# A change to a kernel

A Trainium2 kernel in raw Bass. Each change is traced through the code before it is run; then its result is given, and at the end why.

## The inputs

The reference program's inputs, by name, type and shape:

~~~text
x: float32 [4, 256, 128]
ctx_1024: float32 [4, 256, 128]
L0_attn_Wq: float32 [128, 128]
L0_attn_Wk: float32 [128, 128]
L0_attn_Wv: float32 [128, 128]
L0_attn_Wo: float32 [128, 128]
L0_xattn_W_kv: float32 [128, 256]
L0_xattn_W_q: float32 [128, 128]
L0_xattn_W_proj: float32 [128, 128]
L0_xattn_b_proj: float32 [128]
L0_ffn_gate_w: float32 [128, 8]
L0_ffn_w1: float32 [8, 128, 512]
L0_ffn_b1: float32 [8, 512]
L0_ffn_w2: float32 [8, 512, 128]
L0_ffn_b2: float32 [8, 128]
~~~

## The kernel

This version passes the check below.

~~~python
from contextlib import ExitStack
import concourse.bass as bass
from concourse import mybir
ALU = mybir.AluOpType
ACT = mybir.ActivationFunctionType
AX_X = mybir.AxisListType.X
F32 = mybir.dt.float32
BF16 = mybir.dt.bfloat16
U32 = mybir.dt.uint32
NB, S, D = 4, 256, 128
P = 128
NT = S // P
NH, HD = 16, 8
NG, GH = 4, 4
NE, TOPK, FF = 8, 2, 512
NC = FF // P
NPART = 3
ROWS = 96
MAXROW = 96
VW = 32
SCALE = float(HD) ** -0.5
EPS = 1e-5
MASKED = -2.0 ** 100
LAG = 6
NJOB = 2 * NB
GRP_UNITS = (3, 4)
def plan():
    before, after_a, after_b = {}, {}, {}
    def put(where, n, *step):
        where.setdefault(n, []).append(step)
    start = [("ln_stats", 0, 0), ("ln_apply", 0, 0), ("ln_turn", 0, 0), ("ln_stats", 0, 1), ("init_stack", 0, 0),
             ("ln_apply", 0, 1), ("constants", 0, 0), ("qk_self", 0, 0), ("ln_turn", 0, 1), ("stack_write", 0, 0),
             ("ln_stats", 0, 2), ("ln_stats", 0, 3),
             ("stack_read", 0, 0), ("init_v", 0, 0), ("v_self", 0, 0), ("qk_self", 0, 1),
             ("ln_apply", 0, 2), ("ln_apply", 0, 3), ("ln_turn", 0, 2), ("ln_turn", 0, 3), ("init_stack", 0, 1),
             ("stack_write", 0, 1), ("stack_read", 0, 1), ("init_v", 0, 1)]
    for b in (2, 3):
        n = 4 * b - 8
        put(after_b, n + 1, "qk_self", 0, b)
        put(after_b, n + 3, "init_stack", 0, b)
        put(after_b, n + 4, "stack_write", 0, b)
        put(after_b, n + 5, "stack_read", 0, b)
        put(after_b, n + 6, "init_v", 0, b)
    for b in range(1, NB):
        put(after_b, 4 * b, "v_self", 0, b)
    for j in range(NJOB):
        s, b = divmod(j, NB)
        n = 4 * j
        put(after_a, n + 4, "max_rows", s, b)
        m = n + LAG + 5
        put(after_a, m, "o_turn", s, b)
        put(after_b, m, "o_back", s, b)
        put(after_a, m + 1, "o_proj", s, b)
        put(after_a, m + 1, "ln_stats", s + 1, b)
        put(after_b, m + 1, "ln_apply", s + 1, b)
        put(after_a, m + 2, "ln_turn", s + 1, b)
        if s == 0:
            put(after_b, m - 2, "ctx_turn", 1, b)
            put(after_a, m - 1, "k_cross", 1, b)
            put(after_b, m + 1, "stack_write_k", 1, b)
            put(after_b, m + 1, "v_cross", 1, b)
            put(after_a, m + 2, "stack_read_k", 1, b)
            put(after_b, m + 2, "q_cross", 1, b)
            put(after_b, m + 2, "stack_write", 1, b)
            put(after_b, m + 3, "stack_read", 1, b)
        else:
            put(after_b, m + 2, "route_mean", 2, b)
            put(after_a, m + 3, "route", 2, b)
            put(after_b, m + 3, "route_pick", 2, b)
    ffn = [("moe_up", 0), ("moe_up", 1), ("moe_down", 0)]
    for n in range(2, 2 * NB):
        ffn += [("moe_up", n), ("moe_down", n - 1)]
        if n % 2 == 0:
            ffn.append(("moe_out", n - 1))
    ffn += [("moe_down", 2 * NB - 1), ("moe_out", 2 * NB - 1)]
    for n, k in ((LAG + 32, 3), (LAG + 33, 2), (LAG + 34, 3), (LAG + 35, 3)):
        for f in ffn[:k]:
            put(after_b, n, f[0], f[1] % 2, f[1] // 2)
        del ffn[:k]
    order = list(start)
    for n in range(NJOB * NG + LAG + 6):
        halves = [[], []]
        for kind, m in (("scores_max", n), ("scores_exp", n - LAG)):
            if 0 <= m < NJOB * NG:
                s, b = divmod(m // NG, NB)
                for u in range(GRP_UNITS[s]):
                    halves[u // 2].append((u, (kind, s, b, m % NG, u)))
        for half, extra in zip(range(2), (after_a, after_b)):
            order += [step for _, step in sorted(halves[half])]
            m = n - LAG - 1
            if 0 <= m < NJOB * NG:
                order.append(("values", *divmod(m // NG, NB), m % NG, half))
            order += extra.get(n, [])
    order += [(f[0], f[1] % 2, f[1] // 2) for f in ffn]
    uses = {"ln_turn": 1, "qk_self": 2, "v_self": 1, "ctx_turn": 1, "k_cross": 1, "v_cross": 1, "q_cross": 1,
            "max_rows": 1, "o_turn": 2, "o_back": 1, "o_proj": 1, "route": 1}
    count, total, steps = [0, 0], 0, []
    a_unit = b_unit = 0
    norms = {}
    for kind, s, b, *g in order:
        misc = []
        for _ in range(uses.get(kind, 0)):
            bank = total % 2
            count[bank] += 1
            misc.append((bank, count[bank]))
            total += 1
        st = dict(kind=kind, s=s, b=b, g=g[0] if g else 0, u=g[1] if g else 0, misc=misc, unit=0, norm=norms.get(kind, 0))
        if kind == "scores_max":
            st["unit"] = a_unit
            a_unit += 1
        if kind == "scores_exp":
            st["unit"] = b_unit
            b_unit += 1
        norms[kind] = norms.get(kind, 0) + 1
        steps.append(st)
    return steps, a_unit, b_unit
def a_units_until(job):
    return sum(NG * GRP_UNITS[j // NB] for j in range(job + 1))
def b_units_until(group):
    return sum(GRP_UNITS[n // (NG * NB)] for n in range(group + 1))
def build(nc, x, ctx_in, w_self, w_cross, b_proj, rope, gate_w, w1_biases, w2, out):
    steps, a_total, b_total = plan()
    use = {(st["kind"], st["s"], st["b"]): st["misc"] for st in steps if st["misc"]}
    scratch_q = nc.dram_tensor("scratch_q", [2, NB, NPART, P, S], BF16).ap()
    scratch_k = nc.dram_tensor("scratch_k", [2, NB, NPART, P, S], BF16).ap()
    with ExitStack() as ctx:
        def sb(name, shape, dt=F32):
            return ctx.enter_context(nc.sbuf_tensor(name, shape, dt))
        def sem(name):
            return ctx.enter_context(nc.semaphore(name))
        def sems(name, n=NB):
            return [sem(f"{name}{i}") for i in range(n)]
        res = sb("res", [P, NB, NT, D])
        ctx_tok = sb("ctx_tok", [P, NB, NT, D])
        wS = sb("wS", [P, 6, D])
        wC = sb("wC", [P, 4, D])
        gate_sb = sb("gate_sb", [P, NE])
        rope_sb = sb("rope_sb", [P, 2, S])
        bproj = sb("bproj", [P, D])
        ident = sb("ident", [P, P])
        ident16 = sb("ident16", [P, P], BF16)
        mask16 = sb("mask16", [P, GH, P], BF16)
        mask16T = sb("mask16T", [P, GH, P], BF16)
        ones = sb("ones", [P, P])
        neg_half = sb("neg_half", [P, NT])
        euler = sb("euler", [P, NE])
        stats = sb("stats", [P, NB, NT, 6])
        mv = sb("mv", [P, NB, NT, 2])
        rstd = sb("rstd", [P, NB, NT])
        xn = sb("xn", [P, NB, NT, D])
        xnT = sb("xnT", [P, NB, S])
        ctxT = sb("ctxT", [P, NB, S])
        rot = sb("rot", [P, 2, 2, 2, S])
        kc = sb("kc", [P, 2, S])
        parts = sb("parts", [P, NB, 2, NPART, S], BF16)
        stackQ = sb("stackQ", [MAXROW + 2, NB, NH, S], BF16)
        stackK = sb("stackK", [MAXROW + 2, NB, NH, S], BF16)
        V = sb("V", [P, NB, NT, NH, VW])
        negmax = sb("negmax", [P, NB, NT * NH])
        maxT = sb("maxT", [NT * NH, NB, 2, P], BF16)
        E = sb("E", [P, 3, GH, NT, S])
        oT = sb("oT", [P, 2, NG, S])
        rden = sb("rden", [P, 2, NT, NH])
        oN = sb("oN", [P, 2, NT, D])
        oNT = sb("oNT", [P, 2, S])
        seqsum = sb("seqsum", [P, NB, 1])
        small = sb("small", [P, NB, 8, NE])
        top_i = sb("top_i", [P, NB, NE], U32)
        b2row = sb("b2row", [1, NB, TOPK, D])
        NW = 4
        w1s = sb("w1s", [P, NW, FF + NC])
        w2s = sb("w2s", [P, NW, NC, D])
        hid = sb("hid", [P, 2, NC, S])
        psA = ctx.enter_context(nc.psum_tensor("psA", [P, 2, 512], F32))
        psB = ctx.enter_context(nc.psum_tensor("psB", [P, 2, 512], F32))
        psV = ctx.enter_context(nc.psum_tensor("psV", [P, 2, 512], F32))
        psM = ctx.enter_context(nc.psum_tensor("psM", [P, 2, 512], F32))
        x_in, ctx_loaded = sems("x_in"), sem("ctx_loaded")
        wS_in, wC_in, rope_in = sem("wS_in"), sem("wC_in"), sem("rope_in")
        gate_in, bproj_in = sem("gate_in"), sem("bproj_in")
        ident_set, consts, stack_init, v_init = sem("ident_set"), sem("consts"), sems("stack_init"), sem("v_init")
        misc_full, misc_taken = sems("misc_full", 2), sems("misc_taken", 2)
        var_ready, rstd_ready, xn_ready = sem("var_ready"), sem("rstd_ready"), sem("xn_ready")
        parts_self, parts_k, parts_q = sems("parts_self"), sems("parts_k"), sems("parts_q")
        scr_q, scr_k = sems("scr_q"), sems("scr_k")
        q_in, k_in, maxrow_in = sems("q_in"), sems("k_in"), sems("maxrow_in")
        a_full, a_taken = sem("a_full"), sem("a_taken")
        b_full, b_taken = sem("b_full"), sem("b_taken")
        v_full, v_taken = sem("v_full"), sem("v_taken")
        oN_ready = sem("oN_ready")
        probs_ready = sem("probs_ready")
        seqrep, bias_added = sem("seqrep"), sem("bias_added")
        chosen, weights_ready = sem("chosen"), sem("weights_ready")
        b2_in, b2_scaled = sems("b2_in"), sem("b2_scaled")
        w1_in, w2_in, w2_scaled = sems("w1_in", NW), sems("w2_in", NW), sem("w2_scaled")
        up_full, gelu_done, down_done = sem("up_full"), sem("gelu_done"), sem("down_done")
        y_taken = sem("y_taken")
        stored = sem("stored")
        dve_own, pool_own, act_own = sem("dve_own"), sem("pool_own"), sem("act_own")
        block = ctx.enter_context(nc.Block())
        @block.sync
        def _(sp):
            for b in range(NB):
                sp.dma_start(res[:, b], x[b].rearrange("(t p) d -> p t d", p=P)).then_inc(x_in[b], 16)
                if b == 0:
                    sp.dma_start(wS[:, :, :], w_self).then_inc(wS_in, 16)
                    sp.dma_start(rope_sb[:, :, :], rope).then_inc(rope_in, 16)
            sp.dma_start(ctx_tok[:, :, :, :],
                         ctx_in.rearrange("b (t p) d -> p (b t) d", p=P)).then_inc(ctx_loaded, 16)
            sp.dma_start(wC[:, :, :], w_cross).then_inc(wC_in, 16)
            sp.dma_start(gate_sb[:, :], gate_w).then_inc(gate_in, 16)
            sp.dma_start(bproj[:, :], b_proj.partition_broadcast(P)).then_inc(bproj_in, 16)
            def write_parts(s, b, which, scratch, done):
                sp.dma_start(scratch[s, b].rearrange("i p t -> p i t"),
                             parts[:, b, which]).then_inc(done, 16)
            def read_q(s, b):
                sp.wait_ge(scr_q[b], 16 * (s + 1))
                for i in range(NPART):
                    r = i * NPART * HD
                    src = scratch_q[s, b, i]
                    thrice = bass.AP(src.tensor, src.offset, [[0, NPART], [NH * S, HD], [1, NH * S]])
                    sp.dma_start(stackQ[r:r + NPART * HD, b], thrice).then_inc(q_in[b], 16)
            def read_k(s, b):
                sp.wait_ge(scr_k[b], 16 * (s + 1))
                for i in range(NPART):
                    r = i * NPART * HD
                    sp.dma_start(stackK[r:r + NPART * HD, b],
                                 scratch_k[s, b].rearrange("i (d h) t -> (i d) h t", h=NH)).then_inc(k_in[b], 16)
            expert = 0
            for st in steps:
                kind, s, b = st["kind"], st["s"], st["b"]
                if kind == "stack_write" and s == 0:
                    sp.wait_ge(parts_self[b], 1)
                    write_parts(s, b, 1, scratch_k, scr_k[b])
                    write_parts(s, b, 0, scratch_q, scr_q[b])
                if kind == "stack_read" and s == 0:
                    sp.wait_ge(stack_init[b], 2)
                    read_k(s, b)
                    read_q(s, b)
                if kind == "stack_write_k":
                    sp.wait_ge(parts_k[b], 1)
                    write_parts(s, b, 1, scratch_k, scr_k[b])
                if kind == "stack_read_k":
                    sp.wait_ge(b_full, b_units_until(NG * (b + 1) - 1))
                    read_k(s, b)
                if kind == "stack_write" and s == 1:
                    sp.wait_ge(parts_q[b], 1)
                    write_parts(s, b, 0, scratch_q, scr_q[b])
                if kind == "stack_read" and s == 1:
                    read_q(s, b)
                if kind == "max_rows":
                    sp.wait_ge(misc_taken[st["misc"][0][0]], st["misc"][0][1])
                    for i in range(2):
                        for t in range(NT):
                            sp.dma_start(stackQ[MAXROW + i:MAXROW + i + 1, b, :, t * P:(t + 1) * P],
                                         maxT[t * NH:(t + 1) * NH, b, i, :]).then_inc(maxrow_in[b], 16)
                if kind == "route_pick":
                    sp.wait_ge(chosen, b + 1)
                    for k in range(TOPK):
                        n = b * TOPK + k
                        e = sp.value_load(top_i[0:1, b, k:k + 1], min_val=0, max_val=NE - 1)
                        if n >= NW:
                            sp.wait_ge(down_done, n - NW + 1)
                        sp.dma_start(w1s[:, n % NW, :],
                                     w1_biases[bass.ds(e, 1), 0:P].rearrange("e p f -> p (e f)")).then_inc(w1_in[n % NW], 16)
                        sp.dma_start(w2s[:, n % NW, :, :],
                                     w2[bass.ds(e, 1), 0:FF].rearrange("e (c p) d -> p (e c) d", p=P)).then_inc(w2_in[n % NW], 16)
                        sp.dma_start(b2row[:, b, k, :],
                                     w2[bass.ds(e, 1), FF:FF + 1].rearrange("e o d -> (e o) d")).then_inc(b2_in[b], 16)
                if kind == "moe_out":
                    sp.wait_ge(y_taken, b + 1)
                    sp.dma_start(out[b].rearrange("(t p) d -> p t d", p=P), res[:, b]).then_inc(stored, 16)
            sp.wait_ge(stored, 16 * NB)
        @block.gpsimd
        def _(pool):
            own = [0]
            def then(ins):
                own[0] += 1
                ins.then_inc(pool_own, 1)
                pool.wait_ge(pool_own, own[0])
            def split(src, dst, ready):
                then(pool.tensor_copy(dst[:, :, 0], src))
                then(pool.tensor_tensor(src, src, dst[:, :, 0], ALU.subtract))
                then(pool.tensor_copy(dst[:, :, 1], src))
                pool.tensor_tensor(dst[:, :, 2], src, dst[:, :, 1], ALU.subtract).then_inc(ready, 1)
            def constants():
                pool.memset(ones[:, :], 1.0).then_inc(consts, 1)
                pool.memset(euler[:, :], 2.718281828459045).then_inc(consts, 1)
                then(pool.memset(ident16[:, :], 0.0))
                pool.affine_select(out=ident16[:, :], in_=ident16[:, :], compare_op=ALU.not_equal, fill=1.0, base=0,
                                   pattern=[[-1, P]], channel_multiplier=1).then_inc(consts, 1)
                for m, sign in ((mask16, 1), (mask16T, -1)):
                    then(pool.memset(m[:, :, :], 0.0))
                    pool.affine_select(out=m[:, :, :], in_=m[:, :, :], compare_op=ALU.is_ge, fill=MASKED, base=0,
                                       pattern=[[0, GH], [-sign, P]], channel_multiplier=sign).then_inc(consts, 1)
            then(pool.memset(neg_half[:, :], -0.5))
            then(pool.memset(ident[:, :], 0.0))
            pool.affine_select(out=ident[:, :], in_=ident[:, :], compare_op=ALU.not_equal, fill=1.0, base=0,
                               pattern=[[-1, P]], channel_multiplier=1).then_inc(ident_set, 1)
            def init_v(b):
                then(pool.memset(V[:, b], 0.0))
                pool.memset(V[:, b, :, :, HD:HD + 1], 1.0).then_inc(v_init, 1)
                pool.wait_ge(v_init, b + 1)
            def init_stack(b):
                pool.memset(stackQ[0:ROWS, b].bitcast(F32), 0.0).then_inc(stack_init[b], 1)
                pool.memset(stackK[:, b].bitcast(F32), ONES16).then_inc(stack_init[b], 1)
            def rsqrt_var(n, b):
                pool.wait_ge(var_ready, n + 1)
                then(pool.tensor_scalar(rstd[:, b, :], mv[:, b, :, 1], EPS, None, ALU.add))
                pool.tensor_tensor(rstd[:, b, :], rstd[:, b, :], neg_half[:, :], ALU.pow).then_inc(rstd_ready, 1)
                pool.wait_ge(rstd_ready, n + 1)
            for st in steps:
                kind, s, b, misc, unit = st["kind"], st["s"], st["b"], st["misc"], st["unit"]
                if kind == "ln_stats":
                    rsqrt_var(st["norm"], b)
                if kind == "constants":
                    constants()
                if kind == "init_v":
                    init_v(b)
                if kind == "init_stack":
                    init_stack(b)
                if kind == "qk_self" and b >= 1:
                    for bank, k in misc:
                        pool.wait_ge(misc_taken[bank], k)
                    cs, sn = rot[:, b % 2, 0], rot[:, b % 2, 1]
                    then(pool.tensor_tensor(cs, cs, sn, ALU.add))
                    split(cs, parts[:, b], parts_self[b])
                if kind == "q_cross":
                    if b == 0:
                        pool.wait_ge(bproj_in, 16)
                    pool.wait_ge(xn_ready, NB + b + 1)
                    pool.tensor_tensor(res[:, b], res[:, b],
                                       bproj[:, :].rearrange("p (o d) -> p o d", o=1).to_broadcast([P, NT, D]),
                                       ALU.add).then_inc(bias_added, 1)
                if kind == "k_cross":
                    bank, k = misc[0]
                    pool.wait_ge(misc_taken[bank], k)
                    kk = kc[:, b % 2:b % 2 + 1]
                    split(kk, parts[:, b, 1:2], parts_k[b])
                if kind == "route":
                    bank, k = misc[0]
                    pool.wait_ge(misc_taken[bank], k)
                    pool.tensor_tensor(small[:, b, 1], euler[:, :], small[:, b, 0], ALU.pow).then_inc(probs_ready, 1)
                if kind == "moe_up" and s == 0:
                    pool.wait_ge(weights_ready, b + 1)
                    pool.wait_ge(b2_in[b], 16 * TOPK)
                    for k in range(TOPK):
                        pool.tensor_scalar(b2row[:, b, k], b2row[:, b, k], small[0:1, b, 6, k:k + 1], None,
                                           ALU.mult).then_inc(b2_scaled, 1)
        @block.vector
        def _(dve):
            own = [0]
            def then(ins):
                own[0] += 1
                ins.then_inc(dve_own, 1)
                dve.wait_ge(dve_own, own[0])
            def split(src, dst, ready):
                then(dve.tensor_copy(dst[:, :, 0], src))
                then(dve.tensor_tensor(src, src, dst[:, :, 0], ALU.subtract))
                then(dve.tensor_copy(dst[:, :, 1], src))
                dve.tensor_tensor(dst[:, :, 2], src, dst[:, :, 1], ALU.subtract).then_inc(ready, 1)
            for st in steps:
                kind, s, b, g, misc, unit = st["kind"], st["s"], st["b"], st["g"], st["misc"], st["unit"]
                job = s * NB + b
                if kind == "ln_stats":
                    if s == 0:
                        dve.wait_ge(x_in[b], 16)
                    for t in range(NT):
                        last = dve.bn_stats(stats[:, b, t, :], res[:, b, t, :])
                        if t == NT - 1:
                            then(last)
                    for t in range(NT):
                        last = dve.bn_aggr(mv[:, b, t, :], stats[:, b, t, :])
                    last.then_inc(var_ready, 1)
                if kind == "ln_apply":
                    dve.wait_ge(rstd_ready, st["norm"] + 1)
                    for t in range(NT):
                        last = dve.tensor_scalar(xn[:, b, t, :], res[:, b, t, :], mv[:, b, t, 0:1], rstd[:, b, t:t + 1],
                                                 ALU.subtract, ALU.mult)
                    last.then_inc(xn_ready, 1)
                if kind == "qk_self":
                    if b == 0:
                        dve.wait_ge(rope_in, 16)
                    if b == 3:
                        dve.wait_ge(parts_self[b - 2], 1)
                    for i, (bank, k) in enumerate(misc):
                        dve.wait_ge(misc_full[bank], k)
                        table = rope_sb[:, i:i + 1, :].to_broadcast([P, 2, S])
                        dve.tensor_tensor(rot[:, b % 2, i], psM[:, bank].rearrange("p (a t) -> p a t", a=2), table,
                                          ALU.mult).then_inc(misc_taken[bank], 1)
                    if b == 0:
                        for bank, k in misc:
                            dve.wait_ge(misc_taken[bank], k)
                        cs = rot[:, b % 2, 0]
                        then(dve.tensor_tensor(cs, cs, rot[:, b % 2, 1], ALU.add))
                        split(cs, parts[:, b], parts_self[b])
                if kind == "q_cross":
                    bank, k = misc[0]
                    dve.wait_ge(misc_full[bank], k)
                    qq, dst = rot[:, b % 2, 0, 0], parts[:, b, 0]
                    then(dve.tensor_copy(dst[:, 0], psM[:, bank, 0:S]))
                    dve.tensor_tensor(qq, psM[:, bank, 0:S], dst[:, 0], ALU.subtract).then_inc(misc_taken[bank], 1)
                    dve.wait_ge(misc_taken[bank], k)
                    then(dve.tensor_copy(dst[:, 1], qq))
                    dve.tensor_tensor(dst[:, 2], qq, dst[:, 1], ALU.subtract).then_inc(parts_q[b], 1)
                if kind == "scores_max":
                    u, bank = st["u"], unit % 2
                    dve.wait_ge(a_full, unit + 1)
                    if s == 0 and u == 0:
                        cols, nh = g * GH, GH
                    elif s == 0:
                        cols, nh = NH + g * GH + 2 * (u - 1), 2
                    else:
                        cols, nh = (u // 2) * NH + g * GH + 2 * (u % 2), 2
                    dve.tensor_reduce(negmax[:, b, cols:cols + nh], psA[:, bank].rearrange("p (h k) -> p h k", h=nh),
                                      AX_X, ALU.max, negate=True).then_inc(a_taken, 1)
                if kind == "max_rows":
                    bank, k = misc[0]
                    dve.wait_ge(misc_full[bank], k)
                    if s == 1:
                        dve.wait_ge(maxrow_in[b], 64)
                    m = psM[0:NT * NH, bank, 0:P]
                    then(dve.tensor_copy(maxT[:, b, 0, :], m))
                    dve.tensor_tensor(maxT[:, b, 1, :], m, maxT[:, b, 0, :], ALU.subtract).then_inc(misc_taken[bank], 1)
                if kind == "o_turn":
                    for t, (bank, k) in enumerate(misc):
                        dve.wait_ge(misc_full[bank], k)
                        o = psM[:, bank].rearrange("p (h c) -> p h c", c=VW)
                        then(dve.reciprocal(rden[:, job % 2, t, :], o[:, :, HD]))
                        r = rden[:, job % 2, t, :].rearrange("p (h o) -> p h o", o=1).to_broadcast([P, NH, HD])
                        dve.tensor_tensor(oN[:, job % 2, t, :].rearrange("p (h c) -> p h c", c=HD), o[:, :, 0:HD], r,
                                          ALU.mult).then_inc(misc_taken[bank], 1)
                if kind == "o_proj":
                    bank, k = misc[0]
                    dve.wait_ge(misc_full[bank], k)
                    if s == 1:
                        dve.wait_ge(bias_added, b + 1)
                    y = psM[:, bank, 0:S].rearrange("p (t d) -> p t d", t=NT)
                    dve.tensor_tensor(res[:, b], res[:, b], y, ALU.add).then_inc(misc_taken[bank], 1)
                    dve.wait_ge(misc_taken[bank], k)
                if kind == "route_mean":
                    turned = use[("ln_turn", 2, b)][0]
                    dve.wait_ge(misc_taken[turned[0]], turned[1])
                    dve.tensor_scalar(xn[:, b, 0, :], ones[:, :], seqsum[:, b, 0:1], 1.0 / S, ALU.mult,
                                      ALU.mult).then_inc(seqrep, 1)
                if kind == "route":
                    bank, k = misc[0]
                    dve.wait_ge(misc_full[bank], k)
                    v = small[:, b]
                    then(dve.tensor_reduce(v[:, 3, 0:1], psM[:, bank, 0:NE], AX_X, ALU.max))
                    dve.tensor_scalar(v[:, 0], psM[:, bank, 0:NE], v[:, 3, 0:1], None,
                                      ALU.subtract).then_inc(misc_taken[bank], 1)
                if kind == "route_pick":
                    v = small[:, b]
                    dve.wait_ge(probs_ready, b + 1)
                    then(dve.max(v[:, 4], v[:, 1]))
                    dve.max_index(top_i[:, b, :], v[:, 4], v[:, 1]).then_inc(chosen, 1)
                    then(dve.tensor_tensor(v[:, 5, 0:1], v[:, 4, 0:1], v[:, 4, 1:2], ALU.add))
                    then(dve.reciprocal(v[:, 5, 1:2], v[:, 5, 0:1]))
                    dve.tensor_scalar(v[:, 6, 0:TOPK], v[:, 4, 0:TOPK], v[:, 5, 1:2], None,
                                      ALU.mult).then_inc(weights_ready, 1)
                    dve.wait_ge(weights_ready, b + 1)
                if kind == "moe_up":
                    n = b * TOPK + s
                    dve.wait_ge(w2_in[n % NW], 16 * (n // NW + 1))
                    dve.tensor_scalar(w2s[:, n % NW], w2s[:, n % NW], small[:, b, 6, s:s + 1], None,
                                      ALU.mult).then_inc(w2_scaled, 1)
                if kind == "moe_out":
                    dve.wait_ge(down_done, TOPK * (b + 1))
                    dve.tensor_tensor(res[:, b], res[:, b], psV[:, b % 2, 0:S].rearrange("p (t d) -> p t d", t=NT),
                                      ALU.add).then_inc(y_taken, 1)
        @block.scalar
        def _(act):
            for st in steps:
                kind, s, b, g, misc, unit = st["kind"], st["s"], st["b"], st["g"], st["misc"], st["unit"]
                job = s * NB + b
                if kind == "ln_turn":
                    bank, k = misc[0]
                    act.wait_ge(misc_full[bank], k)
                    if s < 2:
                        act.activation(xnT[:, b, :], psM[:, bank, 0:S], ACT.Copy).then_inc(misc_taken[bank], 1)
                    else:
                        act.activation(xnT[:, b, :], psM[:, bank, 0:S], ACT.Copy,
                                       accum_out=seqsum[:, b, 0:1]).then_inc(misc_taken[bank], 1)
                if kind == "ctx_turn":
                    bank, k = misc[0]
                    act.wait_ge(misc_full[bank], k)
                    act.activation(ctxT[:, b, :], psM[:, bank, 0:S], ACT.Copy).then_inc(misc_taken[bank], 1)
                if kind in ("v_self", "v_cross"):
                    bank, k = misc[0]
                    act.wait_ge(misc_full[bank], k)
                    if kind == "v_self":
                        act.wait_ge(v_init, b + 1)
                    else:
                        act.wait_ge(v_full, NG * (b + 1))
                    act.activation(V[:, b, :, :, 0:HD],
                                   psM[:, bank, 0:S].rearrange("p (t h d) -> p t h d", t=NT, h=NH),
                                   ACT.Copy).then_inc(misc_taken[bank], 1)
                if kind == "k_cross":
                    bank, k = misc[0]
                    act.wait_ge(misc_full[bank], k)
                    if b >= 2:
                        act.wait_ge(parts_k[b - 2], 1)
                    act.activation(kc[:, b % 2], psM[:, bank, 0:S], ACT.Copy).then_inc(misc_taken[bank], 1)
                if kind == "scores_exp":
                    grp = job * NG + g
                    u, bank = st["u"], unit % 2
                    if grp >= 3 and u == 0:
                        act.wait_ge(v_full, grp - 2)
                    act.wait_ge(b_full, unit + 1)
                    if s == 0 and u < 2:
                        dst = E[:, grp % 3, 2 * u:2 * u + 2, 0, :]
                    elif s == 0:
                        dst = E[:, grp % 3, :, 1, P:S]
                    else:
                        dst = E[:, grp % 3, 2 * (u % 2):2 * (u % 2) + 2, u // 2, :]
                    act.activation(dst, psB[:, bank].rearrange("p (h q) -> p h q", h=dst.shape[1]), ACT.Exp,
                                   scale=SCALE).then_inc(b_taken, 1)
                if kind == "values" and st["u"] == 1:
                    grp = job * NG + g
                    act.wait_ge(v_full, grp + 1)
                    if g == 0 and job >= 2:
                        for bank, k in use[("o_turn", *divmod(job - 2, NB))]:
                            act.wait_ge(misc_full[bank], k)
                    act.activation(oT[:, job % 2, g, :], psV[:, grp % 2, 0:S], ACT.Copy).then_inc(v_taken, 1)
                if kind == "o_back":
                    bank, k = misc[0]
                    act.wait_ge(misc_full[bank], k)
                    act.activation(oNT[:, job % 2, :], psM[:, bank, 0:S], ACT.Copy).then_inc(misc_taken[bank], 1)
                if kind == "moe_up":
                    n = b * TOPK + s
                    if n >= 2:
                        act.wait_ge(down_done, n - 1)
                    ps = (psA, psB)[n % 2]
                    act.wait_ge(w1_in[n % NW], 16 * (n // NW + 1))
                    for c in range(NC):
                        if c % 2 == 0:
                            act.wait_ge(up_full, 2 * n + c // 2 + 1)
                        act.activation(hid[:, n % 2, c, :], ps[:, c // 2, (c % 2) * S:(c % 2 + 1) * S], ACT.Gelu,
                                       bias=w1s[:, n % NW, FF + c:FF + c + 1]).then_inc(gelu_done, 1)
        @block.tensor
        def _(pe):
            def misc_free(bank, k):
                if k > 1:
                    pe.wait_ge(misc_taken[bank], k - 1)
            def taken(kind, s, b):
                for bank, k in use[(kind, s, b)]:
                    pe.wait_ge(misc_taken[bank], k)
            def turn(src, bank):
                for t in range(NT):
                    last = pe.transpose(psM[:, bank, t * P:(t + 1) * P], src[:, t, :], ident[:, :])
                return last
            for st in steps:
                kind, s, b, g, misc, unit = st["kind"], st["s"], st["b"], st["g"], st["misc"], st["unit"]
                job = s * NB + b
                for bank, k in misc[:1]:
                    misc_free(bank, k)
                bank, k = misc[0] if misc else (0, 0)
                if kind == "ln_turn":
                    if s == 0 and b == 0:
                        pe.wait_ge(ident_set, 1)
                    pe.wait_ge(xn_ready, st["norm"] + 1)
                    turn(xn[:, b], bank).then_inc(misc_full[bank], 1)
                if kind == "qk_self":
                    if b == 0:
                        pe.wait_ge(wS_in, 16)
                    taken("ln_turn", 0, b)
                    for i, (bank, k) in enumerate(misc):
                        misc_free(bank, k)
                        for a in range(2):
                            last = pe.matmul(psM[:, bank, a * S:(a + 1) * S], wS[:, 2 * i + a, :], xnT[:, b, :],
                                             start=True, stop=True)
                        last.then_inc(misc_full[bank], 1)
                if kind == "v_self":
                    for t in range(NT):
                        last = pe.matmul(psM[:, bank, t * P:(t + 1) * P], xnT[:, b, t * P:(t + 1) * P], wS[:, 4, :],
                                         start=True, stop=True)
                    last.then_inc(misc_full[bank], 1)
                if kind == "ctx_turn":
                    if b == 0:
                        pe.wait_ge(ctx_loaded, 16)
                    turn(ctx_tok[:, b], bank).then_inc(misc_full[bank], 1)
                if kind == "k_cross":
                    if b == 0:
                        pe.wait_ge(wC_in, 16)
                    taken("ctx_turn", 1, b)
                    pe.matmul(psM[:, bank, 0:S], wC[:, 1, :], ctxT[:, b, :], start=True,
                              stop=True).then_inc(misc_full[bank], 1)
                if kind == "v_cross":
                    for t in range(NT):
                        last = pe.matmul(psM[:, bank, t * P:(t + 1) * P], ctxT[:, b, t * P:(t + 1) * P], wC[:, 2, :],
                                         start=True, stop=True)
                    last.then_inc(misc_full[bank], 1)
                if kind == "q_cross":
                    taken("ln_turn", 1, b)
                    pe.matmul(psM[:, bank, 0:S], wC[:, 0, :], xnT[:, b, :], start=True,
                              stop=True).then_inc(misc_full[bank], 1)
                if kind == "scores_max":
                    u, bank = st["u"], unit % 2
                    if unit == 0:
                        pe.wait_ge(consts, 5)
                    if g == 0 and u == 0:
                        pe.wait_ge(q_in[b], 16 * NPART * (s + 1))
                        pe.wait_ge(k_in[b], 16 * NPART * (s + 1))
                    if unit >= 2:
                        pe.wait_ge(a_taken, unit - 1)
                    if s == 0 and u == 0:
                        heads, t, keys = range(g * GH, (g + 1) * GH), 0, P
                    elif s == 0:
                        heads, t, keys = range(g * GH + 2 * (u - 1), g * GH + 2 * u), 1, S
                    else:
                        heads, t, keys = range(g * GH + 2 * (u % 2), g * GH + 2 * (u % 2) + 2), u // 2, S
                    for i, h in enumerate(heads):
                        last = pe.matmul(psA[:, bank, i * keys:(i + 1) * keys], stackQ[0:ROWS, b, h, t * P:(t + 1) * P],
                                         stackK[0:ROWS, b, h, 0:keys], start=(s == 1 or i == 0), stop=(s == 1),
                                         skip_group_check=True)
                    if s == 0:
                        blocks = psA[:, bank].rearrange("p (h k) -> p h k", h=len(heads))[:, :, keys - P:keys]
                        last = pe.matmul(blocks, ident16[:, :], mask16[:, 0:len(heads), :], start=False, stop=True,
                                         skip_group_check=True)
                    last.then_inc(a_full, 1)
                if kind == "max_rows":
                    pe.wait_ge(a_taken, a_units_until(job))
                    pe.transpose(psM[0:NT * NH, bank, 0:P], negmax[:, b, :], ident[:, :]).then_inc(misc_full[bank], 1)
                if kind == "scores_exp":
                    u, bank = st["u"], unit % 2
                    if g == 0 and u == 0:
                        pe.wait_ge(maxrow_in[b], 64 * (s + 1))
                    if unit >= 2:
                        pe.wait_ge(b_taken, unit - 1)
                    if s == 0 and u < 2:
                        heads, t, q0 = range(g * GH + 2 * u, g * GH + 2 * u + 2), 0, 0
                    elif s == 0:
                        heads, t, q0 = range(g * GH, (g + 1) * GH), 1, P
                    else:
                        heads, t, q0 = range(g * GH + 2 * (u % 2), g * GH + 2 * (u % 2) + 2), u // 2, 0
                    n = S - q0
                    for i, h in enumerate(heads):
                        last = pe.matmul(psB[:, bank, i * n:(i + 1) * n], stackK[:, b, h, t * P:(t + 1) * P],
                                         stackQ[:, b, h, q0:S], start=(s == 1 or i == 0), stop=(s == 1),
                                         skip_group_check=True)
                    if s == 0:
                        blocks = psB[:, bank].rearrange("p (h q) -> p h q", h=len(heads))[:, :, 0:P]
                        last = pe.matmul(blocks, ident16[:, :], mask16T[:, 0:len(heads), :], start=False, stop=True,
                                         skip_group_check=True)
                    last.then_inc(b_full, 1)
                if kind == "values":
                    grp, t = job * NG + g, st["u"]
                    if t == 0:
                        if grp >= 2:
                            pe.wait_ge(v_taken, grp - 1)
                        if g == 0:
                            taken("v_self" if s == 0 else "v_cross", s, b)
                        pe.wait_ge(b_taken, b_units_until(grp))
                    q0 = P if s == 0 and t == 1 else 0
                    for i in range(GH):
                        last = pe.matmul(psV[i * VW:(i + 1) * VW, grp % 2, q0:S], V[:, b, t, g * GH + i, :],
                                         E[:, grp % 3, i, t, q0:S], start=(t == 0), stop=(t == 1),
                                         skip_group_check=True, tile_position=(0, i * VW))
                    if t == 1:
                        last.then_inc(v_full, 1)
                if kind == "o_turn":
                    pe.wait_ge(v_taken, NG * (job + 1))
                    for t, (bank, k) in enumerate(misc):
                        misc_free(bank, k)
                        for i in range(NG):
                            last = pe.transpose(psM[:, bank, i * P:(i + 1) * P], oT[:, job % 2, i, t * P:(t + 1) * P],
                                                ident[:, :])
                        last.then_inc(misc_full[bank], 1)
                if kind == "o_back":
                    taken("o_turn", s, b)
                    turn(oN[:, job % 2], bank).then_inc(misc_full[bank], 1)
                if kind == "o_proj":
                    taken("o_back", s, b)
                    w = wS[:, 5, :] if s == 0 else wC[:, 3, :]
                    for t in range(NT):
                        last = pe.matmul(psM[:, bank, t * P:(t + 1) * P], oNT[:, job % 2, t * P:(t + 1) * P], w,
                                         start=True, stop=True)
                    last.then_inc(misc_full[bank], 1)
                if kind == "route":
                    if b == 0:
                        pe.wait_ge(gate_in, 16)
                    pe.wait_ge(seqrep, b + 1)
                    pe.matmul(psM[:, bank, 0:NE], xn[:, b, 0, :], gate_sb[:, :], start=True,
                              stop=True).then_inc(misc_full[bank], 1)
                if kind == "moe_up":
                    n = b * TOPK + s
                    if n == 0:
                        taken("ln_turn", 2, b)
                        pe.wait_ge(a_taken, a_total)
                        pe.wait_ge(b_taken, b_total)
                    if n >= 2:
                        pe.wait_ge(gelu_done, NC * (n - 1))
                    pe.wait_ge(w1_in[n % NW], 16 * (n // NW + 1))
                    ps = (psA, psB)[n % 2]
                    for c in range(NC):
                        last = pe.matmul(ps[:, c // 2, (c % 2) * S:(c % 2 + 1) * S],
                                         w1s[:, n % NW, c * P:(c + 1) * P], xnT[:, b, :], start=True, stop=True)
                        if c % 2:
                            last.then_inc(up_full, 1)
                if kind == "moe_down":
                    n = b * TOPK + s
                    if n == 0:
                        pe.wait_ge(v_taken, NJOB * NG)
                    if s == 0:
                        if b >= 2:
                            pe.wait_ge(y_taken, b - 1)
                        pe.wait_ge(b2_scaled, TOPK * (b + 1))
                        for t in range(NT):
                            for k in range(TOPK):
                                pe.matmul(psV[:, b % 2, t * P:(t + 1) * P], ones[0:1, :], b2row[:, b, k, :],
                                          start=(t == 0 and k == 0), stop=False, skip_group_check=True)
                    pe.wait_ge(w2_scaled, n + 1)
                    for c in range(NC):
                        pe.wait_ge(gelu_done, NC * n + c + 1)
                        for t in range(NT):
                            last = pe.matmul(psV[:, b % 2, t * P:(t + 1) * P], hid[:, n % 2, c, t * P:(t + 1) * P],
                                             w2s[:, n % NW, c, :], start=False,
                                             stop=(s == TOPK - 1 and c == NC - 1), skip_group_check=True)
                    last.then_inc(down_done, 1)
ONES16 = 1.0 + 0x3F80 * 2.0 ** -23
def kernel(x, ctx_1024, L0_attn_Wq, L0_attn_Wk, L0_attn_Wv, L0_attn_Wo, L0_xattn_W_kv, L0_xattn_W_q,
           L0_xattn_W_proj, L0_xattn_b_proj, L0_ffn_gate_w, L0_ffn_w1, L0_ffn_b1, L0_ffn_w2, L0_ffn_b2):
    import numpy as np
    import concourse.bacc as bacc
    from concourse.bass_utils import run_bass_kernel_spmd as run
    by_dim = np.arange(NH * HD).reshape(NH, HD).T.reshape(-1)
    turned = np.roll(np.arange(NH * HD).reshape(NH, HD), HD // 2, axis=1).T.reshape(-1)
    wq, wk = np.asarray(L0_attn_Wq), np.asarray(L0_attn_Wk)
    w_self = np.stack([wq[by_dim].T, wk[by_dim].T, wq[turned].T, wk[turned].T,
                       np.asarray(L0_attn_Wv).T, np.asarray(L0_attn_Wo).T], axis=1)
    kv = np.asarray(L0_xattn_W_kv)
    w_cross = np.stack([np.asarray(L0_xattn_W_q)[:, by_dim], kv[:, :D][:, by_dim], kv[:, D:],
                        np.asarray(L0_xattn_W_proj)], axis=1)
    freq = np.float32(1.0) / np.float32(10000.0) ** (np.arange(0, HD, 2, dtype=np.float32) / np.float32(HD))
    angle = np.outer(np.arange(S, dtype=np.float32), freq.astype(np.float32)).astype(np.float32)
    angle = np.concatenate([angle, angle], axis=1).T
    sign = np.where(np.arange(HD) < HD // 2, -1.0, 1.0).astype(np.float32)[:, None]
    rope = np.stack([np.repeat(np.cos(angle), NH, axis=0), np.repeat(np.sin(angle) * sign, NH, axis=0)], axis=1)
    b1_chunks = np.asarray(L0_ffn_b1).reshape(NE, NC, P).transpose(0, 2, 1)
    w1_biases = np.concatenate([np.asarray(L0_ffn_w1), b1_chunks], axis=2)
    w2_bias = np.concatenate([np.asarray(L0_ffn_w2), np.asarray(L0_ffn_b2)[:, None]], axis=1)
    arrays = {
        "x_dram": x, "ctx_dram": ctx_1024, "w_self_dram": w_self, "w_cross_dram": w_cross,
        "b_proj_dram": np.asarray(L0_xattn_b_proj), "rope_dram": rope.astype(np.float32), "gate_dram": L0_ffn_gate_w,
        "w1_dram": w1_biases, "w2_dram": w2_bias,
    }
    arrays = {k: np.ascontiguousarray(v) for k, v in arrays.items()}
    nc = bacc.Bacc("TRN2", target_bir_lowering=False, num_devices=1)
    args = [nc.dram_tensor(k, v.shape, mybir.dt.from_np(v.dtype), kind="ExternalInput").ap() for k, v in arrays.items()]
    out = nc.dram_tensor("out_dram", (NB, S, D), F32, kind="ExternalOutput").ap()
    build(nc, *args, out)
    r = run(nc, [arrays], core_ids=[0])
    return r.results[0]["out_dram"]
~~~

## The check

Each version is built for the chip and then run in the instruction-level simulator with its race detector on. The run must end, and the outputs must be finite and agree with the reference within bounds. A version can fail by a data race, a semaphore race, a deadlock, NaN or inf, wrong values, a read of memory that it has not written, or a refusal by the build. The simulator fills memory that was never written with NaN and refuses most reads of bytes that still belong to an earlier tile. The race detector takes semaphore waits and drains, with what follows from them, as order. Queue order serves between TensorE's matmuls and transposes, except in the row-tile case below; on another engine it does not order a compute instruction's write after an earlier compute instruction's read, whatever the distance. It also counts as data races, when nothing orders them, two engines on one PSUM bank and 32-partition quadrant, reads included; two matmuls from different row tiles of one tiling mode into one bank and quadrant; and two Pool instructions in which different Q7 cores both read or both write the same 16 partitions, the cores being counted from each operand's start partition. A wait on an engine's compute instruction covers its earlier compute instructions. Most reads of SBUF or PSUM bytes last written under another tensor's name are refused, padding included.

## Change 1, to the kernel above

~~~diff
--- before.py
+++ after.py
@@ -21,13 +21,13 @@
 SCALE = float(HD) ** -0.5
 EPS = 1e-5
 MASKED = -2.0 ** 100
-LAG = 6
+LAG = 12
 NJOB = 2 * NB
 GRP_UNITS = (3, 4)
 def plan():
-    before, after_a, after_b = {}, {}, {}
-    def put(where, n, *step):
-        where.setdefault(n, []).append(step)
+    extra = {}
+    def put(half, *step):
+        extra.setdefault(half, []).append(step)
     start = [("ln_stats", 0, 0), ("ln_apply", 0, 0), ("ln_turn", 0, 0), ("ln_stats", 0, 1), ("init_stack", 0, 0),
              ("ln_apply", 0, 1), ("constants", 0, 0), ("qk_self", 0, 0), ("ln_turn", 0, 1), ("stack_write", 0, 0),
              ("ln_stats", 0, 2), ("ln_stats", 0, 3),
@@ -35,62 +35,62 @@
              ("ln_apply", 0, 2), ("ln_apply", 0, 3), ("ln_turn", 0, 2), ("ln_turn", 0, 3), ("init_stack", 0, 1),
              ("stack_write", 0, 1), ("stack_read", 0, 1), ("init_v", 0, 1)]
     for b in (2, 3):
-        n = 4 * b - 8
-        put(after_b, n + 1, "qk_self", 0, b)
-        put(after_b, n + 3, "init_stack", 0, b)
-        put(after_b, n + 4, "stack_write", 0, b)
-        put(after_b, n + 5, "stack_read", 0, b)
-        put(after_b, n + 6, "init_v", 0, b)
+        n = 8 * b - 16
+        put(n + 3, "qk_self", 0, b)
+        put(n + 7, "init_stack", 0, b)
+        put(n + 9, "stack_write", 0, b)
+        put(n + 11, "stack_read", 0, b)
+        put(n + 13, "init_v", 0, b)
     for b in range(1, NB):
-        put(after_b, 4 * b, "v_self", 0, b)
+        put(8 * b + 1, "v_self", 0, b)
     for j in range(NJOB):
         s, b = divmod(j, NB)
-        n = 4 * j
-        put(after_a, n + 4, "max_rows", s, b)
-        m = n + LAG + 5
-        put(after_a, m, "o_turn", s, b)
-        put(after_b, m, "o_back", s, b)
-        put(after_a, m + 1, "o_proj", s, b)
-        put(after_a, m + 1, "ln_stats", s + 1, b)
-        put(after_b, m + 1, "ln_apply", s + 1, b)
-        put(after_a, m + 2, "ln_turn", s + 1, b)
+        n = 2 * NG * j
+        put(n + 2 * NG, "max_rows", s, b)
+        m = n + LAG + 10
+        put(m, "o_turn", s, b)
+        put(m + 1, "o_back", s, b)
+        put(m + 2, "o_proj", s, b)
+        put(m + 2, "ln_stats", s + 1, b)
+        put(m + 3, "ln_apply", s + 1, b)
+        put(m + 4, "ln_turn", s + 1, b)
         if s == 0:
-            put(after_b, m - 2, "ctx_turn", 1, b)
-            put(after_a, m - 1, "k_cross", 1, b)
-            put(after_b, m + 1, "stack_write_k", 1, b)
-            put(after_b, m + 1, "v_cross", 1, b)
-            put(after_a, m + 2, "stack_read_k", 1, b)
-            put(after_b, m + 2, "q_cross", 1, b)
-            put(after_b, m + 2, "stack_write", 1, b)
-            put(after_b, m + 3, "stack_read", 1, b)
+            put(m - 3, "ctx_turn", 1, b)
+            put(m - 2, "k_cross", 1, b)
+            put(m + 3, "stack_write_k", 1, b)
+            put(m + 3, "v_cross", 1, b)
+            put(m + 4, "stack_read_k", 1, b)
+            put(m + 5, "q_cross", 1, b)
+            put(m + 5, "stack_write", 1, b)
+            put(m + 7, "stack_read", 1, b)
         else:
-            put(after_b, m + 2, "route_mean", 2, b)
-            put(after_a, m + 3, "route", 2, b)
-            put(after_b, m + 3, "route_pick", 2, b)
+            put(m + 5, "route_mean", 2, b)
+            put(m + 6, "route", 2, b)
+            put(m + 7, "route_pick", 2, b)
     ffn = [("moe_up", 0), ("moe_up", 1), ("moe_down", 0)]
     for n in range(2, 2 * NB):
         ffn += [("moe_up", n), ("moe_down", n - 1)]
         if n % 2 == 0:
             ffn.append(("moe_out", n - 1))
     ffn += [("moe_down", 2 * NB - 1), ("moe_out", 2 * NB - 1)]
-    for n, k in ((LAG + 32, 3), (LAG + 33, 2), (LAG + 34, 3), (LAG + 35, 3)):
+    last = 2 * NG * NJOB + LAG
+    for half, k in ((last + 1, 3), (last + 3, 2), (last + 5, 3), (last + 7, 3)):
         for f in ffn[:k]:
-            put(after_b, n, f[0], f[1] % 2, f[1] // 2)
+            put(half, f[0], f[1] % 2, f[1] // 2)
         del ffn[:k]
     order = list(start)
-    for n in range(NJOB * NG + LAG + 6):
-        halves = [[], []]
-        for kind, m in (("scores_max", n), ("scores_exp", n - LAG)):
-            if 0 <= m < NJOB * NG:
-                s, b = divmod(m // NG, NB)
-                for u in range(GRP_UNITS[s]):
-                    halves[u // 2].append((u, (kind, s, b, m % NG, u)))
-        for half, extra in zip(range(2), (after_a, after_b)):
-            order += [step for _, step in sorted(halves[half])]
-            m = n - LAG - 1
-            if 0 <= m < NJOB * NG:
-                order.append(("values", *divmod(m // NG, NB), m % NG, half))
-            order += extra.get(n, [])
+    for half in range(last + 14):
+        units = []
+        for kind, m in (("scores_max", half), ("scores_exp", half - LAG)):
+            n, h = divmod(m, 2)
+            if 0 <= n < NJOB * NG:
+                s, b = divmod(n // NG, NB)
+                units += [(u - 2 * h, (kind, s, b, n % NG, u)) for u in range(2 * h, min(2 * h + 2, GRP_UNITS[s]))]
+        order += [step for _, step in sorted(units, key=lambda unit: unit[0])]
+        n, h = divmod(half - LAG - 2, 2)
+        if 0 <= n < NJOB * NG:
+            order.append(("values", *divmod(n // NG, NB), n % NG, h))
+        order += extra.get(half, [])
     order += [(f[0], f[1] % 2, f[1] // 2) for f in ffn]
     uses = {"ln_turn": 1, "qk_self": 2, "v_self": 1, "ctx_turn": 1, "k_cross": 1, "v_cross": 1, "q_cross": 1,
             "max_rows": 1, "o_turn": 2, "o_back": 1, "o_proj": 1, "route": 1}
@@ -156,7 +156,7 @@
         stackQ = sb("stackQ", [MAXROW + 2, NB, NH, S], BF16)
         stackK = sb("stackK", [MAXROW + 2, NB, NH, S], BF16)
         V = sb("V", [P, NB, NT, NH, VW])
-        negmax = sb("negmax", [P, NB, NT * NH])
+        negmax = sb("negmax", [P, NB, NH, NT])
         maxT = sb("maxT", [NT * NH, NB, 2, P], BF16)
         E = sb("E", [P, 3, GH, NT, S])
         oT = sb("oT", [P, 2, NG, S])
@@ -251,9 +251,8 @@
                 if kind == "max_rows":
                     sp.wait_ge(misc_taken[st["misc"][0][0]], st["misc"][0][1])
                     for i in range(2):
-                        for t in range(NT):
-                            sp.dma_start(stackQ[MAXROW + i:MAXROW + i + 1, b, :, t * P:(t + 1) * P],
-                                         maxT[t * NH:(t + 1) * NH, b, i, :]).then_inc(maxrow_in[b], 16)
+                        sp.dma_start(stackQ[MAXROW + i:MAXROW + i + 1, b].rearrange("o h (t q) -> o (h t) q", t=NT),
+                                     maxT[:, b, i, :]).then_inc(maxrow_in[b], 16)
                 if kind == "route_pick":
                     sp.wait_ge(chosen, b + 1)
                     for k in range(TOPK):
@@ -407,18 +406,18 @@
                     u, bank = st["u"], unit % 2
                     dve.wait_ge(a_full, unit + 1)
                     if s == 0 and u == 0:
-                        cols, nh = g * GH, GH
+                        h, nh, t = g * GH, GH, 0
                     elif s == 0:
-                        cols, nh = NH + g * GH + 2 * (u - 1), 2
+                        h, nh, t = g * GH + 2 * (u - 1), 2, 1
                     else:
-                        cols, nh = (u // 2) * NH + g * GH + 2 * (u % 2), 2
-                    dve.tensor_reduce(negmax[:, b, cols:cols + nh], psA[:, bank].rearrange("p (h k) -> p h k", h=nh),
+                        h, nh, t = g * GH + 2 * (u % 2), 2, u // 2
+                    dve.tensor_reduce(negmax[:, b, h:h + nh, t], psA[:, bank].rearrange("p (h k) -> p h k", h=nh),
                                       AX_X, ALU.max, negate=True).then_inc(a_taken, 1)
                 if kind == "max_rows":
                     bank, k = misc[0]
                     dve.wait_ge(misc_full[bank], k)
                     if s == 1:
-                        dve.wait_ge(maxrow_in[b], 64)
+                        dve.wait_ge(maxrow_in[b], 32)
                     m = psM[0:NT * NH, bank, 0:P]
                     then(dve.tensor_copy(maxT[:, b, 0, :], m))
                     dve.tensor_tensor(maxT[:, b, 1, :], m, maxT[:, b, 0, :], ALU.subtract).then_inc(misc_taken[bank], 1)
@@ -621,11 +620,11 @@
                     last.then_inc(a_full, 1)
                 if kind == "max_rows":
                     pe.wait_ge(a_taken, a_units_until(job))
-                    pe.transpose(psM[0:NT * NH, bank, 0:P], negmax[:, b, :], ident[:, :]).then_inc(misc_full[bank], 1)
+                    pe.transpose(psM[0:NT * NH, bank, 0:P], negmax[:, b], ident[:, :]).then_inc(misc_full[bank], 1)
                 if kind == "scores_exp":
                     u, bank = st["u"], unit % 2
                     if g == 0 and u == 0:
-                        pe.wait_ge(maxrow_in[b], 64 * (s + 1))
+                        pe.wait_ge(maxrow_in[b], 32 * (s + 1))
                     if unit >= 2:
                         pe.wait_ge(b_taken, unit - 1)
                     if s == 0 and u < 2:
~~~

### Trace

1. Hunks in order.
- `LAG` goes from 6 (groups) to 12 (half-groups), and `before/after_a/after_b` become one dict `extra` keyed by half.
- All `put` calls are renumbered, and the ffn table starts from `last`.
- The order loop runs over halves, with a new sort key.
- `negmax` becomes `[P, NB, NH, NT]`, the same 32 values per batch.
- SP `max_rows`: four DMAs become two, through a rearranged `stackQ` row, on `maxrow_in`.
- DVE `scores_max`: output index `[h:h+nh, t]`. DVE `max_rows` waits for 32 instead of 64.
- PE `max_rows`: transpose input `negmax[:, b]`. PE `scores_exp` waits for `32*(s+1)`.

2. Renumbering. An old `after_a` entry at n is half 2n, and an `after_b` entry is half 2n+1.
- For b=2 the old n=0 entries n+1, n+3, n+4, n+5, n+6 in `after_b` are halves 3, 7, 9, 11, 13. The new ones are the same, since `8*2-16=0`. For b=3 both give base 8.
- `v_self`: `after_b` 4b is 8b+1, equal.
- `max_rows`: 2(4j+4) = 8j+8, equal.
- `m`: old 4j+11 in `after_a` is half 8j+22; new is 8j+12+10.
- From m: `o_back` +1, `o_proj` and `ln_stats` +2, `ln_apply` +3, `ln_turn` +4. The old m-2 in b is -3, m-1 in a is -2, m+1 in b is +3, m+2 in a is +4, m+2 in b is +5, m+3 in a is +6, m+3 in b is +7. Every new line carries these numbers.

3. ffn. Old LAG+32=38 in b is half 77; new `last` is 2*4*8+12=76, and last+1=77. The others are 79, 81, 83, equal. The loop formerly covered halves 0..87 and now covers 0..89. The latest put is j=7: 78+7=85, inside. The two extra halves hold nothing, as scores end at 75 and values at 77. Each old list maps to exactly one half and the put order is unchanged, so order inside each list is kept.

4. The loop. At half 0, m=0, n=0, h=0: units 0 and 1. At half 1, h=1: for s=0 `range(2, 3)` gives u=2; for s=1 `range(2, 4)` gives 2 and 3. For exp, half-12 has the same parity, so h agrees. Values use half-14, that is group n-7 with h as its t, as `n - LAG - 1` gave. Negative m gives negative n and is skipped. At half 75 the exp argument is 63, group 31, u=2 and 3: complete.

5. Does the sort differ? The old one compared `(u, (kind, ...))`, so "scores_exp" preceded "scores_max" at equal u. The new key compares only u-2h and the sort is stable, so max now precedes exp. Could this deadlock or race? At half 12 PE issues max unit 18 (group 6, u=0), which waits `a_taken` 17, from DVE steps earlier in the plan. Then exp unit 0 waits `maxrow_in[0]`, fed by `max_rows` at half 8. Its transpose precedes both on PE, and its SP and DVE steps depend only on earlier steps. Max uses psA and exp psB, so no bank is shared. Unit counters are per kind and unchanged. Every engine walks the same list, so the swap leaves every wait pointing backwards.

6. Does E reuse survive? Exp for group G starts at half 2G+12 and waits `v_full` G-2, made by values of group G-3 at half 2G+9. That is earlier on PE. The stackQ overwrite for cross, at half 8b+29, comes after self exp of b ends at 8b+19, and SP has waited `b_full` in `stack_read_k` at 8b+26. Cross max of b starts at 8b+32. Closed.

7. New negmax layout. s=0, u=0, g=0: `negmax[:, b, 0:4, 0]`, step 2. u=1: heads 0,1 with t=1; u=2: heads 2,3 with t=1. PE computes the same heads and t: `range(g*GH+2*(u-1), ...)`, t=1. s=1, u=3: heads g*4+2, +3, t=1, matching `u // 2`. All 32 columns are written before the transpose, which waits `a_taken` for `a_units_until(job)`. Interleaved writes by one engine touch different bytes. An fp32 strided SBUF output is legal for the reduce.

8. Transpose operand. `negmax[:, b]` is `[128, 16, 2]`, contiguous, 32 elements per partition, output `[32, 128]`. The Trainium skill (TensorE: Matmul & The Clock Gate) describes a transpose as a matmul with the data as one operand, `in.T @ identity`; 32 columns are within the array. The hardware access pattern admits these two free dimensions, which are contiguous and so one run of 32 elements. Whether the builder compares two-dimensional shapes is not printed; this is a residual risk. Row r of the result is h*2+t.

9. DMA. `stackQ[96+i:97+i, b]` is `[1, 16, 256]`; the split and merge gives (h t) with step 128, count 32, since h steps 256 = 2*128. It is mergeable, `[1, 32, 128]`. The source `maxT[:, b, i, :]` is `[32, 128]`, so maxT row 2h+t lands at h*256 + t*128: head h, queries of tile t. This is the placement that exp reads through `stackQ[:, b, h, q0:S]`. The destination stays in one partition through dim 0, and the source spans partitions only in dim 0. Element count is 4096 on both sides, bf16 on both, so no cast is needed on SP.

10. Semaphores. Two DMAs of 16 make 32 per job and batch. PE waits 32 then 64, which are full totals, so no partial completion can satisfy them: the Trainium skill (DMA: Bandwidth & Descriptors) says only the full increment means the data landed, and both DMAs are included. DVE in s=1 waits 32 before rewriting maxT, covering both reads of s=0. The s=1 DMAs are issued only after DVE's `misc_taken`, hence after that wait, and after SP's `b_full` wait, which follows PE's wait for 32. No other reader of `maxrow_in` remains.

11. Weighing. The schedule is the same except for the max/exp swap, whose waits all point backwards. The layout agrees among the reduce, transpose and DMA. The riskiest access is the three-dimensional transpose input together with the merged DMA row. Bytes and order are closed by `negmax[:, b, h:h+nh, t]` and `"o h (t q) -> o (h t) q"`; only a builder shape check could object. The forecast is a pass.

Verdict before the run: it passes the check (chance of passing: 85 in 100).

### Result

The version passed the check.

## Why change 1 passed

A near version deadlocked:

~~~text
DeadlockException: Deadlock detected!
simulate(): machine quiescent with 22 timeline(s) still parked — deadlock:
  core 0 I-1236: parked on SemWait { wait: SyncWait { sync_type: semaphore, id: 158, ant_name: Some("b_full"), wait_mode: sem_ge_imm, wait_value: Some(1), wait_reg: None }, receive_overhead_ns: 8 }
  core 0 I-1799: parked on SemWait { wait: SyncWait { sync_type: semaphore, id: 152, ant_name: Some("maxrow_in0"), wait_mode: sem_ge_imm, wait_value: Some(64), wait_reg: None }, receive_overhead_ns: 29 }
[cut]
~~~

From that version to this one (the hunks that bear on the fault; 5 others are left out):

~~~diff
--- before.py
+++ after.py
@@ -22,11 +22,11 @@
 EPS = 1e-5
 MASKED = -2.0 ** 100
-LAG = 4
+LAG = 12
 NJOB = 2 * NB
 GRP_UNITS = (3, 4)
 def plan():
-    before, after_a, after_b = {}, {}, {}
-    def put(where, n, *step):
-        where.setdefault(n, []).append(step)
+    extra = {}
+    def put(half, *step):
+        extra.setdefault(half, []).append(step)
     start = [("ln_stats", 0, 0), ("ln_apply", 0, 0), ("ln_turn", 0, 0), ("ln_stats", 0, 1), ("init_stack", 0, 0),
              ("ln_apply", 0, 1), ("constants", 0, 0), ("qk_self", 0, 0), ("ln_turn", 0, 1), ("stack_write", 0, 0),
@@ -36,36 +36,36 @@
              ("stack_write", 0, 1), ("stack_read", 0, 1), ("init_v", 0, 1)]
     for b in (2, 3):
-        n = 4 * b - 8
-        put(after_b, n + 1, "qk_self", 0, b)
-        put(after_b, n + 3, "init_stack", 0, b)
-        put(after_b, n + 4, "stack_write", 0, b)
-        put(after_b, n + 5, "stack_read", 0, b)
-        put(after_b, n + 6, "init_v", 0, b)
+        n = 8 * b - 16
+        put(n + 3, "qk_self", 0, b)
+        put(n + 7, "init_stack", 0, b)
+        put(n + 9, "stack_write", 0, b)
+        put(n + 11, "stack_read", 0, b)
+        put(n + 13, "init_v", 0, b)
     for b in range(1, NB):
-        put(after_b, 4 * b, "v_self", 0, b)
+        put(8 * b + 1, "v_self", 0, b)
     for j in range(NJOB):
         s, b = divmod(j, NB)
-        n = 4 * j
-        put(after_a, n + 4, "max_rows", s, b)
-        m = n + LAG + 5
-        put(after_a, m, "o_turn", s, b)
-        put(after_b, m, "o_back", s, b)
-        put(after_a, m + 1, "o_proj", s, b)
-        put(after_a, m + 1, "ln_stats", s + 1, b)
-        put(after_b, m + 1, "ln_apply", s + 1, b)
-        put(after_a, m + 2, "ln_turn", s + 1, b)
+        n = 2 * NG * j
+        put(n + 2 * NG, "max_rows", s, b)
+        m = n + LAG + 10
+        put(m, "o_turn", s, b)
+        put(m + 1, "o_back", s, b)
+        put(m + 2, "o_proj", s, b)
+        put(m + 2, "ln_stats", s + 1, b)
+        put(m + 3, "ln_apply", s + 1, b)
+        put(m + 4, "ln_turn", s + 1, b)
         if s == 0:
-            put(after_b, m - 2, "ctx_turn", 1, b)
-            put(after_a, m - 1, "k_cross", 1, b)
-            put(after_b, m + 1, "stack_write_k", 1, b)
-            put(after_b, m + 1, "v_cross", 1, b)
-            put(after_a, m + 2, "stack_read_k", 1, b)
-            put(after_b, m + 2, "q_cross", 1, b)
-            put(after_b, m + 2, "stack_write", 1, b)
-            put(after_b, m + 3, "stack_read", 1, b)
+            put(m - 3, "ctx_turn", 1, b)
+            put(m - 2, "k_cross", 1, b)
+            put(m + 3, "stack_write_k", 1, b)
+            put(m + 3, "v_cross", 1, b)
+            put(m + 4, "stack_read_k", 1, b)
+            put(m + 5, "q_cross", 1, b)
+            put(m + 5, "stack_write", 1, b)
+            put(m + 7, "stack_read", 1, b)
         else:
-            put(after_b, m + 2, "route_mean", 2, b)
-            put(after_a, m + 3, "route", 2, b)
-            put(after_b, m + 3, "route_pick", 2, b)
+            put(m + 5, "route_mean", 2, b)
+            put(m + 6, "route", 2, b)
+            put(m + 7, "route_pick", 2, b)
     ffn = [("moe_up", 0), ("moe_up", 1), ("moe_down", 0)]
     for n in range(2, 2 * NB):
@@ -74,22 +74,22 @@
             ffn.append(("moe_out", n - 1))
     ffn += [("moe_down", 2 * NB - 1), ("moe_out", 2 * NB - 1)]
-    for n, k in ((LAG + 32, 3), (LAG + 33, 2), (LAG + 34, 3), (LAG + 35, 3)):
+    last = 2 * NG * NJOB + LAG
+    for half, k in ((last + 1, 3), (last + 3, 2), (last + 5, 3), (last + 7, 3)):
         for f in ffn[:k]:
-            put(after_b, n, f[0], f[1] % 2, f[1] // 2)
+            put(half, f[0], f[1] % 2, f[1] // 2)
         del ffn[:k]
     order = list(start)
-    for n in range(NJOB * NG + LAG + 6):
-        halves = [[], []]
-        for kind, m in (("scores_max", n), ("scores_exp", n - LAG)):
-            if 0 <= m < NJOB * NG:
-                s, b = divmod(m // NG, NB)
-                for u in range(GRP_UNITS[s]):
-                    halves[u // 2].append((u, (kind, s, b, m % NG, u)))
-        for half, extra in zip(range(2), (after_a, after_b)):
-            order += [step for _, step in sorted(halves[half])]
-            m = n - LAG - 1
-            if 0 <= m < NJOB * NG:
-                order.append(("values", *divmod(m // NG, NB), m % NG, half))
-            order += extra.get(n, [])
+    for half in range(last + 14):
+        units = []
+        for kind, m in (("scores_max", half), ("scores_exp", half - LAG)):
+            n, h = divmod(m, 2)
+            if 0 <= n < NJOB * NG:
+                s, b = divmod(n // NG, NB)
+                units += [(u - 2 * h, (kind, s, b, n % NG, u)) for u in range(2 * h, min(2 * h + 2, GRP_UNITS[s]))]
+        order += [step for _, step in sorted(units, key=lambda unit: unit[0])]
+        n, h = divmod(half - LAG - 2, 2)
+        if 0 <= n < NJOB * NG:
+            order.append(("values", *divmod(n // NG, NB), n % NG, h))
+        order += extra.get(half, [])
     order += [(f[0], f[1] % 2, f[1] // 2) for f in ffn]
     uses = {"ln_turn": 1, "qk_self": 2, "v_self": 1, "ctx_turn": 1, "k_cross": 1, "v_cross": 1, "q_cross": 1,
~~~

The place most easily broken is the lead of `max_rows` over the first `scores_exp` of its job. PE runs its steps in plan order, and exp at `g == 0 and u == 0` waits on `maxrow_in[b]`. That semaphore is raised by SP's DMAs, which need DVE's copy of PE's own `max_rows` transpose.

Here `put(n + 2 * NG, "max_rows", s, b)` gives half 8j+8. The term `half - LAG` with `LAG = 12` puts the first exp at half 8j+12, four halves later. PE's `maxrow_in` wait asks for `32 * (s + 1)` and DVE's for 32; 32 is the total of one job's two DMAs.

In the near version `LAG = 4` counted groups, so exp of group 4j fell in group step 4j+4. `put(after_a, n + 4, "max_rows", s, b)` used that same step, and `order += extra.get(n, [])` came after the units of the half. PE therefore met the exp wait before the transpose that feeds it.

The message shows `maxrow_in0` parked at 64, the near version's `64 * (s + 1)` for s=0, likely on PE. It also shows `b_full` parked at 1, likely the scalar engine's first exp. The deciding rule comes from the code: a wait must not precede, on its own queue, the step that feeds it.

The trace in hindsight. Step 5 decided it: the exp wait at half 12 is fed by `max_rows` at half 8, earlier on PE. Step 2's 8j+8 and step 4's `half - LAG` supply the numbers. The near version's deadlock is the loss of exactly that lead, though step 11 ranked the transpose operand and the DMA row as riskier. Step 8 left open whether the builder accepts the `[128, 16, 2]` transpose input; the pass settles that for the build and simulator, along with the merged DMA row of step 9. A chip run is not run.

To carry over. When a change to a software-pipelined plan alters the lag or its unit, recompute for each job the slot of the producer step and of the first step that waits on it, including the order inside one slot, because a same-queue wait placed ahead of its own producer deadlocks.
